# A change to a kernel

A Trainium2 kernel in raw Bass. Each change is traced through the code before it is run; then its result is given, and at the end why.

## The inputs

From the reference program:

~~~python
kernel_name = 'mk_sandwich_d2_jaxref_r4_1eff1b'
~~~

The reference program's inputs, by name, type and shape:

~~~text
L0_attn_x: float32 [8, 1024, 256]
L0_attn_Wq1: float32 [256, 256]
L0_attn_Wq2: float32 [256, 256]
L0_attn_Wk1: float32 [256, 256]
L0_attn_Wk2: float32 [256, 256]
L0_attn_Wv: float32 [256, 512]
L0_attn_Wo: float32 [512, 256]
L0_attn_lq1: float32 [16, 16]
L0_attn_lk1: float32 [16, 16]
L0_attn_lq2: float32 [16, 16]
L0_attn_lk2: float32 [16, 16]
L0_ffn_W1: float32 [1024, 256]
L0_ffn_b1: float32 [1024]
L0_ffn_W2: float32 [256, 1024]
L0_ffn_b2: float32 [256]
L1_attn_W1: float32 [256, 512]
L1_attn_b1: float32 [512]
L1_attn_W2: float32 [256, 256]
L1_attn_b2: float32 [256]
L1_attn_conv_shared_weight: float32 [16, 15]
L1_ffn_gate_w: float32 [16, 256]
L1_ffn_gate_b: float32 [16]
L1_ffn_We1: float32 [16, 256, 128]
L1_ffn_be1: float32 [16, 128]
L1_ffn_We2: float32 [16, 128, 256]
L1_ffn_be2: float32 [16, 256]
L1_ffn_We3: float32 [16, 256, 128]
L1_ffn_be3: float32 [16, 128]
L1_ffn_ws1: float32 [256, 256]
L1_ffn_bs1: float32 [256]
L1_ffn_ws2: float32 [256, 256]
L1_ffn_bs2: float32 [256]
L1_ffn_ws3: float32 [256, 256]
L1_ffn_bs3: float32 [256]
~~~

## The kernel

This version passes the check below. Parts that the changes do not touch are left out, as marked.

~~~python
import math
from contextlib import ExitStack
import concourse.bass as bass
from concourse import mybir
F32, BF16, U32, F32R = mybir.dt.float32, mybir.dt.bfloat16, mybir.dt.uint32, mybir.dt.float32r
ALU, ACT, AX = mybir.AluOpType, mybir.ActivationFunctionType, mybir.AxisListType
P = 128
B, S, E = 8, 1024, 256
H, D = 16, 16
VD = 2 * D
VC = VD
VO = VD + 1
EC = E // P
GT = 4
GN = GT * P
G = B * S // GN
GB = S // GN
SB = S // P
MATS = 4
# ... lines 20 to 23 left out
NE, NG, INTER, NSH = 16, 4, 128, 2
NX = NE + NSH
EPG = NE // NG
TT = 2 * P
EPS = 1e-5
LAM_INIT = 0.8 - 0.6 * math.exp(-0.3 * (12 - 1))
MASKED = -1e30
BIG = 1e30
class Chain:
    def __init__(self, eng, sem, per_turn=0):
        self.eng, self.sem, self.per, self.base, self.n = eng, sem, per_turn, 0, 0
    def turn(self, g):
        assert self.n in (0, self.per), (self.n, self.per)
        self.base, self.n = g * self.per, 0
    def mark(self, ins):
        ins.then_inc(self.sem, 1)
        self.n += 1
    def wait(self):
        self.eng.wait_ge(self.sem, self.base + self.n)
    def link(self, ins):
        self.mark(ins)
        self.wait()
# ... lines 46 to 69 left out
class Mem:
    def __init__(self, nc, ctx, tag):
        self.nc, self.ctx, self.tag, self.own = nc, ctx, tag, []
    def sb(self, name, shape, dt=F32):
        return self.ctx.enter_context(self.nc.sbuf_tensor(f"{self.tag}_{name}", shape, dt))
    def ps(self, name, shape=(P, 512)):
        return self.ctx.enter_context(self.nc.psum_tensor(f"{self.tag}_{name}", list(shape), F32))
    def sem(self, name):
        self.own.append(self.nc.semaphore(f"{self.tag}_{name}").__enter__())
        return self.own[-1]
# ... lines 80 to 96 left out
def bcast(ap, shape):
    return ap.to_broadcast(shape)
# ... lines 99 to 220 left out
def project(nc, I, C, x_in, parts, values):
# ... lines 222 to 224 left out
    with ExitStack() as ctx:
# ... lines 226 to 229 left out
        stats, mv, var, rstd = m.sb("stats", [P, GT, 6]), m.sb("mv", [P, GT, 2]), m.sb("var", [P, GT]), m.sb("rstd", [P, GT])
# ... lines 231 to 233 left out
        TQ = 4
# ... lines 235 to 237 left out
        tp = [m.ps(f"tp{i}") for i in range(2)]
# ... lines 239 to 268 left out
        def _(pool):
# ... lines 270 to 272 left out
                nc.gpsimd.tensor_tensor(rstd[:], var[:], C["neghalf"][:, 0:GT], ALU.pow).then_inc(rstd_ready, 1)
            def ternary(n, q):
                w, exact = (C[k][:].rearrange("p c n -> p (c n)")[:, q * TW:(q + 1) * TW] for k in (("w1t", "w1r"), ("w2t", "w2r"))[n])
                done = Chain(pool, tern_steps)
# ... lines 277 to 365 left out
        def _(pe):
            def transposes(g):
                pe.wait_ge(xn_ready, g + 1)
                if g:
                    pe.wait_ge(xl_ready, g * EC)
                for c in range(EC):
                    for t in range(GT):
                        ins = nc.tensor.transpose(tp[c][:, t * P:(t + 1) * P], xn[:, t, c * P:(c + 1) * P], C["ident"][:])
                    ins.then_inc(tp_ready, 1)
# ... lines 375 to 401 left out
def attend(nc, I, C, parts, values, heads):
    PARTS6 = [(0, 0), (0, 1), (1, 0), (1, 1), (0, 2), (2, 0)]
    KR = len(PARTS6) * D
    SL = 4
    T = B * H // 2
    HB = GN // P
# ... lines 408 to 413 stand in the diff
    NST = NGR * len(BLOCKS)
    DIAG = [g for g, (half, j, off) in enumerate(GROUPS) if j >= HB * half]
    SUMS = [HB * 2, NGR]
    ITEMS = [(a, mp, i, c) for a in range(2) for mp in range(2) for k in range(HB)
             for i, c in ((HB + k, 0), (k, 0), (HB + k, 1))]
    NI = len(ITEMS)
    NM = 4 * SB
    RING = [("max", n) for n in range(NI)]
    for before, step in ((35, ("turn", 0)), (6, ("rows", 0)), (4, ("turn", 1))):
        RING.insert(before, step)
    RING_AT = [20, 22, 22, 22, 24, 25, 25, 26, 28, 29, 30, 31, 33, 34, 34, 37, 37, 37, 39, 39, 40, 41, 42, 42, 46, 47,
# ... lines 425 to 441 stand in the diff
    with ExitStack() as ctx:
        m = Mem(nc, ctx, "att")
        ops = m.sb("ops", [KR + 3, SL, 2, MATS, S], BF16)
        va = m.sb("va", [P, SL, 2, SB, VC])
        pr = m.sb("p", [P, R, 4, GN])
        mcol = m.sb("mcol", [P, 2, 2, NM])
        mneg = m.sb("mneg", [NM, 2, P])
        mpart = m.sb("mpart", [NM, 3, P], BF16)
# ... lines 450 to 468 stand in the diff
        block = ctx.enter_context(nc.Block())
        @block.sync
# ... lines 471 to 476 stand in the diff
                sp.dma_start(va[:, s].rearrange("p a t v -> p a (t v)"), vd[t]).then_inc(loaded[s], 16)
            def place(t, s):
                sp.wait_ge(mp_ready, t + 1)
                for k in range(3):
                    for a in range(2):
# ... lines 482 to 496 stand in the diff
                    load(t + 3, (t + 3) % SL)
                if t + 1 < T:
                    place(t + 1, (t + 1) % SL)
# ... lines 500 to 509 stand in the diff
                a, mp, i, c = ITEMS[n]
                k, s = RING_NO["max", t, n], t % SL
                if k >= NB:
                    pe.wait_ge(ring_read, k - NB + 1)
                w, diag = min(GN, (i + 1) * P - c * GN), i // HB == c
                ins = nc.tensor.matmul(ring[k % NB][:, 0:w], ops[0:KR, s, a, mp, i * P:(i + 1) * P],
                                       ops[0:KR, s, a, 2 + mp, c * GN:c * GN + w], start=True, stop=not diag)
                if diag:
                    ins = nc.tensor.matmul(ring[k % NB][:, w - P:w], C["identb"][:], C["mask"][:], start=False, stop=True)
                ins.then_inc(ring_ready, 1)
            def max_rows(t):
                k = RING_NO["rows", t, 0]
                pe.wait_ge(max_joined, t + 1)
                pe.wait_ge(ring_read, k - NB + 1)
                nc.tensor.transpose(ring[k % NB][0:NM, 0:P], mcol[:, t % 2, 0], C["ident"][:]).then_inc(ring_ready, 1)
            def turn_sums(t, x):
                k = RING_NO["turn", t, x]
                pe.wait_ge(o_copied, 2 * t + x + 1)
                pe.wait_ge(ring_read, k - NB + 1)
                for b in range(HB):
                    ins = nc.tensor.transpose(ring[k % NB][:, b * P:(b + 1) * P], ot[:, x, b * P:(b + 1) * P], C["ident"][:])
                ins.then_inc(ring_ready, 1)
            def scores(t, n):
                (half, j, off), (a, mp), s = GROUPS[n // 4], BLOCKS[n % 4], t % SL
                if t * NST + n >= NS:
                    pe.wait_ge(exp_done, t * NST + n - NS + 1)
                nc.tensor.matmul(stp[(t * NST + n) % NS][:, off:GN], ops[:, s, a, 2 + mp, j * P:(j + 1) * P],
                                 ops[:, s, a, mp, half * GN + off:(half + 1) * GN], start=True, stop=True).then_inc(st_ready, 1)
            def pv(t, g):
                half, j, off = GROUPS[g]
                if j == 0 and (t or not half):
                    pe.wait_ge(o_copied, 2 * t + 1 - half)
                pe.wait_ge(exp_done, t * NST + 4 * g + 4)
                if g in DIAG:
                    pe.wait_ge(masked, t * len(DIAG) + DIAG.index(g) + 1)
                for b, (a, mp) in enumerate(BLOCKS):
                    row = b * VC
                    ins = nc.tensor.matmul(op[row:row + VC, off:GN], va[:, t % SL, a, j, :], pr[:, g % R, b, off:GN],
                                           start=(j == 0), stop=(j == HB * (half + 1) - 1), tile_position=(0, row))
                ins.then_inc(pv_done, 1)
            pe.wait_ge(loaded[0], LOADS)
# ... lines 551 to 566 stand in the diff
                            if PV_AT[g] == late * NST + n and 0 <= t - late < T:
# ... lines 568 to 574 stand in the diff
                                elif kind == "rows":
                                    max_rows(pair)
                                else:
                                    turn_sums(pair, x)
        @block.scalar
        def _(act):
            def copy_o(t, x):
                act.wait_ge(pv_done, t * NGR + SUMS[x])
# ... lines 583 to 588 stand in the diff
                    off = GROUPS[g][2]
                    if t < T:
                        if b == 0 and t * NGR + g >= R:
                            act.wait_ge(pv_done, t * NGR + g - R + 1)
                        act.wait_ge(st_ready, t * NST + n + 1)
                        act.activation(pr[:, g % R, b, off:GN], stp[(t * NST + n) % NS][:, off:GN], ACT.Exp, scale=SCALE).then_inc(exp_done, 1)
                    for x in range(2):
                        late, at_ = divmod(COPY_AT[x], NST)
                        if n == at_ and 0 <= t - late < T:
# ... lines 598 to 631 stand in the diff
                        d = pr[:, g % R, :, off:off + P]
                        pool.affine_select(out=d, in_=d, compare_op=ALU.is_ge, fill=0.0, base=0,
                                           pattern=[[0, 4], [1, P]], channel_multiplier=-1).then_inc(masked, 1)
        @block.vector
        def _(v):
            mc, nch = Chain(v, mp_steps, 3), Chain(v, norm_steps, 2)
            def reduce_item(t, n):
                a, mp, i, c = ITEMS[n]
                k, col = RING_NO["max", t, n], (2 * a + mp) * SB + i
                v.wait_ge(ring_ready, k + 1)
                v.tensor_reduce(mcol[:, t % 2, c, col:col + 1], ring[k % NB][:, 0:min(GN, (i + 1) * P - c * GN)],
                                AX.X, ALU.max).then_inc(ring_read, 1)
                if n == NI - 1:
                    join_chunks(t, k)
            def join_chunks(t, k):
                v.wait_ge(ring_read, k + 1)
                one, two = (mcol[:, t % 2, c].rearrange("p (h i) -> p h i", i=SB)[:, :, HB:SB] for c in range(2))
                v.tensor_tensor(one, one, two, ALU.max).then_inc(max_joined, 1)
            def max_parts(t):
# ... lines 651 to 655 left out
                v.tensor_scalar(mneg[:, 0], ring[k % NB][0:NM, 0:P], -1.0, None, ALU.mult).then_inc(ring_read, 1)
                v.wait_ge(ring_read, k + 1)
# ... lines 658 to 663 left out
            def norm(t, x):
# ... lines 665 to 667 left out
                if k >= 2:
                    v.wait_ge(joined, 2 * (k - 1))
                if k:
                    v.wait_ge(ring_read, RING_NO["turn", t - 1 + x, 1 - x] + 1)
                o = ring[no % NB][:].rearrange("p (b m w) -> p b m w", b=HB, m=4)
                nch.link(v.reciprocal(rl[:], o[:, :, :, VR]))
                lam = C["neglam"][:, 2 * t:2 * t + 2]
                nch.link(v.tensor_tensor(rl[:, :, 1:4:2], rl[:, :, 1:4:2], bcast(lam.unsqueeze(1), [P, HB, 2]), ALU.mult))
                v.tensor_tensor(o12[:, k % 2], o[:, :, :, 0:VR], bcast(rl[:].unsqueeze(3), [P, HB, 4, VR]), ALU.mult).then_inc(ring_read, 1)
# ... lines 677 to 685 stand in the diff
                        if kind == "max":
                            reduce_item(pair, x)
                        elif kind == "rows":
                            max_parts(pair)
                        else:
                            norm(pair, x)
class Power:
    def __init__(self, C, before):
        self.asked, self.told, self.C, self.before = C["var_ready"], C["rstd_ready"], C, before
    def request(self, ins):
        ins.then_inc(self.asked, 1)
    def receive(self, v, k):
        v.wait_ge(self.told, self.before + k + 1)
    def ask(self, v, ins, k):
        self.request(ins)
        self.receive(v, k)
    def serve(self, nc, pool, var, rstd, k):
# ... lines 703 to 711 stand in the diff
    order = [(g, c) for g in range(2) for c in range(HC)] + [(0, HC + c) for c in range(EC)]
    for g in range(G):
        order += [(g + 2, c) for c in range(HC) if g + 2 < G] + [(g + 1, HC + c) for c in range(EC) if g + 1 < G]
    before = {one: n for n, one in enumerate(order)}
    last = {}
    for n, (g, c) in enumerate(order):
        last[g, c] = max([k for k in range(n) if order[k][1] % 2 == c % 2], default=None)
    return order, before, last
def merge_and_ffn(nc, I, C, heads, x_in, x_out):
    HC = H * VD // P
# ... lines 722 to 732 stand in the diff
        yn, yb, yf, xo = m.sb("yn", [P, GT, E]), m.sb("yb", [P, GT, E]), m.sb("yf", [P, GT, E]), m.sb("xo", [P, 2, GT, E])
        stats, mv = m.sb("stats", [P, 3, GT, 6]), m.sb("mv", [P, 3, GT, 2])
# ... lines 735 to 750 stand in the diff
        block = ctx.enter_context(nc.Block())
# ... lines 752 to 758 stand in the diff
                sp.wait_ge(out_ready, g + 1)
                sp.dma_start(at(og, g), xo[:, g % 2]).then_inc(x_stored[g % 2], 16)
            for g in range(2):
# ... lines 762 to 774 stand in the diff
                if g + 4 < G:
                    sp.wait_ge(x1_ready, g + 3)
                    load_x(g + 4)
            store(G - 1)
            for r in range(2):
                sp.wait_ge(x_stored[r], 16 * G // 2)
# ... lines 781 to 791 stand in the diff
            def bank_free(g, c):
                was = last[g, c]
                if was is None:
                    return
                pe.wait_ge(tp_copied, was + 1)
                if chunks[was][1] >= HC:
# ... lines 798 to 807 stand in the diff
                if g and t % 2 == 0:
                    pe.wait_ge(ya_read, 4 * (g - 1) + 2 * (t // 2) + 2)
                for c in range(HC):
                    ins = nc.tensor.matmul(ya[t // 2][:, t % 2 * E:(t % 2 + 1) * E], mt[:, c, t * P:(t + 1) * P],
                                           C["wo"][:, c], start=(c == 0), stop=(c == HC - 1))
                ins.then_inc(ya_ready, 1)
            def turn_x(g):
                pe.wait_ge(xn_ready, g + 1)
                for c in range(EC):
                    bank_free(g, HC + c)
                    for t in range(GT):
                        ins = nc.tensor.transpose(tp[c % 2][:, t * P:(t + 1) * P], xn[:, g % 2, t, c * P:(c + 1) * P], C["ident"][:])
                    ins.then_inc(tp_ready, 1)
# ... lines 821 to 846 left out
            for g in range(G):
# ... lines 848 to 856 left out
                        turn_x(g + 1)
                for t in range(GT):
# ... lines 859 to 869 stand in the diff
            def x_group(g):
                for c in range(EC):
                    act.wait_ge(tp_ready, turned(g, HC + c))
                    act.activation(xt[:, g % 2, c].bitcast(F32R), tp[c % 2][:], ACT.Copy).then_inc(tp_copied, 1)
            def scaled(dst, src, n, t):
                return act.activation(dst, src, ACT.Identity, bias=nmr[:, n, t:t + 1], scale=rstd[:, n, t:t + 1])
            def norm_merged(g):
                act.wait_ge(ya_scale, g + 1)
                if g:
                    act.wait_ge(x1_ready, g)
                for t in range(GT):
                    scaled(yn[:, t], ya[t // 2][:, t % 2 * E:(t % 2 + 1) * E], 0, t).then_inc(ya_read, 1)
            def norm_x(g):
                act.wait_ge(x1_scale, g + 1)
                if g >= 2:
                    act.wait_ge(tp_ready, turned(g - 2, NTP - 1))
                for t in range(GT):
                    ins = scaled(xn[:, g % 2, t], x1[:, g % 3, t], 1, t)
                ins.then_inc(xn_ready, 1)
# ... lines 889 to 895 left out
            def gelu(g, n):
                act.wait_ge(hid_ready, g * FM + n + 1)
                if g:
# ... lines 899 to 916 stand in the diff
                    if ahead and n in (0, 2):
                        merged(g + 2, n)
                        merged(g + 2, n + 1)
                    gelu(g, n)
                    if n == 3 and g + 1 < G:
                        norm_x(g + 1)
                    if n == 4 and g:
# ... lines 924 to 952 stand in the diff
            def scales(n, k, ready):
                power.receive(v, k)
                v.scalar_tensor_tensor(out=nmr[:, n], in0=mv[:, n, :, 0], scalar=-1.0, in1=rstd[:, n], op0=ALU.mult, op1=ALU.mult).then_inc(ready, 1)
            def merged_stats(g):
                v.wait_ge(ya_ready, (g + 1) * GT)
                spread(0, lambda t: ya[t // 2][:, t % 2 * E:(t % 2 + 1) * E])
            def merged_add(g):
                v.wait_ge(ya_read, 4 * (g + 1))
# ... lines 961 to 963 left out
                v.tensor_tensor(x1[:, g % 3], xs[:, g % 2], yn[:], ALU.add).then_inc(x1_ready, 1)
                v.wait_ge(x1_ready, g + 1)
                spread(1, lambda t: x1[:, g % 3, t])
            def x_low(g):
                for c in range(EC):
                    v.wait_ge(tp_copied, turned(g, HC + c))
                    v.tensor_tensor(xl[:, g % 2, c].bitcast(F32R), tp[c % 2][:], xt[:, g % 2, c], ALU.subtract).then_inc(xl_ready, 1)
# ... lines 971 to 973 left out
            def finish_stats(g):
                if g:
                    v.wait_ge(yf_ready, g)
                for n in range(2):
                    v.wait_ge(yo_ready, g * GT + 2 * n + 2)
                    v.tensor_tensor(yb[:, 2 * n:2 * n + 2], yo[n][:].rearrange("p (t e) -> p t e", t=2),
                                    bcast(C["b2"][:].unsqueeze(1), [P, 2, E]), ALU.add).then_inc(yo_read, 1)
# ... lines 981 to 985 left out
                    v.wait_ge(x_stored[g % 2], 16 * (g // 2))
                v.tensor_tensor(xo[:, g % 2], x1[:, g % 3], yf[:], ALU.add).then_inc(out_ready, 1)
# ... lines 988 to 1015 stand in the diff
                    low_part(g, n)
                if g + 1 < G:
                    x_low(g + 1)
                low_part(g, 5)
                low_part(g, 6)
                if g:
                    finish(g - 1)
# ... lines 1023 to 1030 stand in the diff
            finish_stats(G - 1)
            scales(2, nth["c", G - 1], y_scale)
            finish(G - 1)
def convolve(nc, I, C, x_in, x_out):
# ... lines 1035 to 1040 left out
    with ExitStack() as ctx:
# ... lines 1042 to 1051 left out
        stats, mv, var, rstd = m.sb("stats", [P, SB, 6]), m.sb("mv", [P, SB, 2]), m.sb("var", [P, SB]), m.sb("rstd", [P, SB])
        tap, yo = [m.ps(f"tap{i}") for i in range(NTL)], [m.ps(f"yo{i}") for i in range(2)]
        ap, gpp = m.ps("a"), m.ps("g")
        tp = [ap, gpp]
        x_loaded, x_stored = m.sems("x_loaded", 2), m.sems("x_stored", 2)
        (edges, in_stats, tap_done, out_stats, xn_ready, tp_ready, tp_copied, a_ready, g_ready, sig_done, glu_done,
# ... lines 1058 to 1064 stand in the diff
        @block.sync
        def _(sp):
            def body(b, i, r, left):
# ... lines 1068 to 1077 left out
            for dst, src, sem in expert_weights(I, C):
                sp.dma_start(dst, src).then_inc(sem, 16)
            turns(sp, B, 2, body)
            for r in range(2):
                sp.wait_ge(x_stored[r], 16 * (B // 2 + 1))
# ... lines 1083 to 1091 left out
        def _(pe):
            pe.wait_ge(C["s_conv"], 64)
            pe.wait_ge(edges, 2 + EC * NT)
            def gates(b):
                pe.wait_ge(xn_ready, b + 1)
                wait_pos(pe, glu_done, b * NTL)
                wait_pos(pe, sig_done, b * NTL)
                for n, (c, h) in enumerate(TILES):
                    wait_pos(pe, tp_copied, b * NTL + n - 1)
                    for t in range(GT):
                        ins = nc.tensor.transpose(tp[n % 2][:, t * P:(t + 1) * P], xn[:, h * GT + t, c * P:(c + 1) * P], C["ident"][:])
                    ins.then_inc(tp_ready, 1)
                pe.wait_ge(tp_copied, (b + 1) * NTL)
# ... lines 1105 to 1156 left out
                    v.tensor_scalar(dg[:, c, k], C["ident"][:], C["filt"][:, c, k:k + 1], None, ALU.mult).then_inc(edges, 1)
# ... lines 1158 to 1230 left out
def experts(nc, I, C, x_in, x_out):
    NT2 = (2 * B * S + NE * (TT - 1)) // TT
    REG = B * S + TT
    DUMP = NE * REG
    LEAST = 2 * B * S // TT
    NDUMP = NT2 - LEAST
    SPARE = DUMP - LEAST * TT
    TQ = TT // P
    XB = 4
    RW = E + XB
    XN, YB = 4, 3
    W3, W2, BE2, BI = 2 * INTER, 4 * INTER, 4 * INTER + E, 4 * INTER + 2 * E
    rows = nc.dram_tensor("moe_rows", (DUMP + NDUMP * TT, RW), F32, kind="Internal").ap()
    outs = nc.dram_tensor("moe_outs", (2 * B * S + XB * TT, E), F32, kind="Internal").ap()
    with ExitStack() as ctx:
        m = Mem(nc, ctx, "moe")
        sh = m.sb("sh", [P, G, GT, E])
        work = m.sb("work", [P, 2 * GT * E + XN * 2 * GT * RW + 2 * EC * GN + 4 * GN])
# ... lines 1249 to 1261 left out
        yo, sg, hg = second.take("r t e", r=XB, t=TQ, e=E), second.take("r n", r=2, n=TT), second.take("r n", r=2, n=TT)
# ... lines 1263 to 1268 left out
        stats, mv, var, rstd = m.sb("stats", [P, GT, 6]), m.sb("mv", [P, GT, 2]), m.sb("var", [P, GT]), m.sb("rstd", [P, 2, GT])
# ... lines 1270 to 1278 left out
        pos, base = m.sb("pos", [P, GT, NE]), m.sb("base", [P, NE])
# ... lines 1280 to 1283 left out
        steps, tile_no = m.sb("steps", [P, B * S // TT]), m.sb("tile_no", [P, 1])
# ... lines 1285 to 1291 left out
        tp, rt, ct, h1, h3 = bank[0:2], bank[2], bank[3], bank[4:6], bank[6:8]
# ... lines 1293 to 1296 left out
        (consts, own_steps, scale_ready, xn_ready, tp_ready, xt_ready, lg_ready, lg_shift, exp_done, weighed, sel_ready, cum_ready, slots_ready,
         h1_ready, h3_ready, silu_done, h_done, y_ready, sh_ready, zeros_stored, tab_ready, tabt_ready, rows_ready, w13_ready,
         xgt_ready, tx_ready, hx_ready, sx_done, gx_done, yx_ready, yo_ready, ids_set, ids_ready, yn_ready, out_ready) = (m.sem(n) for n in (
            "consts", "own_steps", "scale_ready", "xn_ready", "tp_ready", "xt_ready", "lg_ready", "lg_shift", "exp_done", "weighed", "sel_ready",
# ... lines 1301 to 1307 stand in the diff
        yin = outs[0:2 * B * S].rearrange("(g t p k) e -> g p t k e", p=P, t=GT, k=2)
        og = x_out.rearrange("(g t p) e -> g p t e", p=P, t=GT)
        block = ctx.enter_context(nc.Block())
        @block.sync
        def _(sp):
# ... lines 1313 to 1323 left out
            for n in range(NDUMP):
                sp.dma_start(rows[DUMP + n * TT:DUMP + (n + 1) * TT].rearrange("(p t) e -> p (t e)", t=TQ), zero[:].rearrange("p t e -> p (t e)")).then_inc(zeros_stored, 16)
            for g in range(G - 2):
                sp.wait_ge(xn_ready, 2 * g + 2)
# ... lines 1328 to 1353 left out
        def _(pool):
            pool.memset(zero[:, :, 0:E], 0.0).then_inc(consts, 1)
            pool.iota(zero[:, :, E:RW], [[1, TQ], [TT, XB]], base=2 * B * S, channel_multiplier=TQ, allow_small_or_imprecise_dtypes=True).then_inc(consts, 1)
# ... lines 1357 to 1359 left out
            pool.iota(rev[:], [[-1, NE]], base=NE, channel_multiplier=0, allow_small_or_imprecise_dtypes=True).then_inc(consts, 1)
# ... lines 1361 to 1411 left out
        def _(pe):
# ... lines 1413 to 1419 left out
                        ins = nc.tensor.transpose(tp[c][:, t * P:(t + 1) * P], xn[:, g % XN, 0, t, c * P:(c + 1) * P], C["ident"][:])
# ... lines 1421 to 1472 left out
                ins = nc.tensor.matmul(tp[0][0:1, n * P:n * P + NT2], tab[0:NT2, n:n + 1], C["ident"][0:NT2, 0:NT2], start=True, stop=True)
# ... lines 1474 to 1476 left out
            def turn(i):
# ... lines 1478 to 1482 left out
                        ins = nc.tensor.transpose(tx[i % 2][:, c * TT + t * P:c * TT + (t + 1) * P], xg[:, i % XB, t, c * P:(c + 1) * P], C["ident"][:])
# ... lines 1484 to 1516 left out
        def _(act):
# ... lines 1518 to 1528 left out
            def normal(g):
# ... lines 1530 to 1532 left out
                for k in range(2):
                    for t in range(GT):
                        ins = act.activation(xn[:, g % XN, k, t, 0:E], xs[:, g % 2, t], ACT.Identity, bias=nmr[:, g % 2, t:t + 1],
                                             scale=rstd[:, g % 2, t:t + 1])
# ... lines 1537 to 1588 left out
        def _(v):
# ... lines 1590 to 1658 left out
            def keep(g):
# ... lines 1660 to 1719 left out
            def biased(i, one):
# ... lines 1721 to 1723 left out
                v.tensor_tensor(yo[:, i % XB], yx[i % 2][:].rearrange("p (t e) -> p t e", t=TQ),
                                bcast(part_of(one, BE2, BE2 + E).unsqueeze(1), [P, TQ, E]), ALU.add).then_inc(yo_ready, 1)
# ... lines 1726 to 1762 left out
def program(nc, I, out):
    with ExitStack() as ctx:
        m = Mem(nc, ctx, "c")
        C = {
            "filt": m.sb("filt", [P, EC, K]), "neglam": m.sb("neglam", [P, B * H]),
            "ident": m.sb("ident", [P, P]), "fold": m.sb("fold", [P, 2 * VO]),
            "thr": m.sb("thr", [P, 2, 2]), "identb": m.sb("identb", [P, P], BF16), "mask": m.sb("mask", [P, P], BF16),
            "tri_g": m.sb("tri_g", [P, NG, NG]), "neghalf": m.sb("neghalf", [P, H * GT]),
            "s_qkv": m.sem("s_qkv"), "s_ffn": m.sem("s_ffn"), "s_conv": m.sem("s_conv"), "s_moe": m.sem("s_moe"), "go": m.sem("go"),
            "var_ready": m.sem("var_ready"), "rstd_ready": m.sem("rstd_ready"),
            "sw": m.sb("sw", [P, NSH, 2 * EC * INTER + E]),
            "xb1": m.sb("xb1", [P, NX]), "xb3": m.sb("xb3", [P, NX]), "bs2": m.sb("bs2", [P, E]),
            "gw": m.sb("gw", [P, EC, NE]), "gb": m.sb("gb", [P, GT, NE]),
# ... lines 1776 to 1782 stand in the diff
            ffn = Mem(nc, until_ffn, "f")
            C["wo"], C["b1"], C["b2"] = ffn.sb("wo", [P, H * VD // P, E]), ffn.sb("b1", [P, FM]), ffn.sb("b2", [P, E])
# ... lines 1785 to 1836 left out
~~~

## The check

Each version is built for the chip and then run in the instruction-level simulator with its race detector on. The run must end, and the outputs must be finite and agree with the reference within bounds. A version can fail by a data race, a semaphore race, a deadlock, NaN or inf, wrong values, a read of memory that it has not written, or a refusal by the build. The simulator fills memory that was never written with NaN and refuses most reads of bytes that still belong to an earlier tile.

## Change 1, to the kernel above

~~~diff
--- before.py
+++ after.py
@@ -408,6 +408,7 @@
     SCALE = 1.0 / math.sqrt(D)
     VR = VC - 1
     R, NB, NS = 6, 4, 3
+    FIRST_BY_SP = 3
     GROUPS = [(half, j, max(0, j - HB * half) * P) for half in (1, 0) for j in range(HB * (half + 1))]
     NGR = len(GROUPS)
     BLOCKS = [(a, mp) for a in range(2) for mp in range(2)]
@@ -425,17 +426,16 @@
                47, 47, 48, 49, 49, 50, 51, 52, 53, 53, 54, 55, 55, 57, 59, 60, 60, 60, 61, 61, 64, 65, 65, 67, 67]
     PV_AT = [10, 10, 15, 21, 27, 27, 35, 35, 38, 44, 48, 48]
     COPY_AT = [35, 48]
-    JOIN_BEFORE = {0: 0, 2: 1}
+    SCALE_AT = 2
     def ring_step(t, k):
         kind, n = RING[k]
         pair = {"max": t + 2, "rows": t + 1, "turn": t - n}[kind]
-        return (kind, pair, n) if 0 <= pair < T else None
+        return (kind, pair, n) if 0 <= pair < T and (kind, t) != ("rows", -1) else None
     RING_NO = {}
     for n in range(NI):
         RING_NO["max", 0, n] = n
-        RING_NO["max", 1, n] = NI + 1 + n
     RING_NO["rows", 0, 0] = NI
-    for t in range(T + 1):
+    for t in range(-1, T + 1):
         for k in range(len(RING)):
             if ring_step(t, k):
                 RING_NO.setdefault(ring_step(t, k), len(RING_NO))
@@ -450,19 +450,21 @@
         ot = m.sb("ot", [P, 2, GN])
         rl = m.sb("rl", [P, HB, 4])
         o12 = m.sb("o12", [P, 2, HB, 4, VR])
-        ofin = m.sb("ofin", [P, 2, 2, SB, VD])
-        osum = m.sb("osum", [P, 2, HB, VC // 2])
+        ofin = m.sb("ofin", [P, 2, SB, 2, VD])
+        od = m.sb("od", [P, 2, 2, HB, VD])
+        osum = m.sb("osum", [P, 2, 2, HB, VC // 2])
+        orms = m.sb("orms", [P, 2, HB])
         ring = [m.ps(f"ring{i}") for i in range(NB)]
         stp = [m.ps(f"st{i}") for i in range(NS)]
         op = m.ps("pv")
         loaded, max_placed, o_stored = m.sems("loaded", SL), m.sems("max_placed", SL), m.sems("o_stored", 2)
         (ones_set, ring_ready, ring_read, max_joined, mp_steps, mp_ready, st_ready, exp_done, masked, pv_done, o_copied,
-         norm_steps, joined, summed, negated, head_ready) = (m.sem(n) for n in (
+         norm_steps, joined, summed, scaled, head_ready) = (m.sem(n) for n in (
              "ones_set", "ring_ready", "ring_read", "max_joined", "mp_steps", "mp_ready", "st_ready", "exp_done", "masked",
-             "pv_done", "o_copied", "norm_steps", "joined", "summed", "negated", "head_ready"))
+             "pv_done", "o_copied", "norm_steps", "joined", "summed", "scaled", "head_ready"))
         pd = parts.rearrange("k m (t a d) n -> t k d a m n", d=D, a=2)
         vd = values.rearrange("(t a) p n -> t p a n", a=2)
-        hd = heads.rearrange("(t a) p n -> t p a n", a=2)
+        hd = heads.rearrange("(b c) p (s h n) -> b h p c s n", c=GB, s=GT, h=H // 2)
         LOADS = 16 * (2 * len(PARTS6) * 2 + 1)
         PLACED = 16 * 6
         ctx.callback(cleared, nc, m)
@@ -471,6 +473,8 @@
         def _(sp):
             def load(t, s):
                 for n, (a, b) in enumerate(PARTS6):
+                    if t == 0 and n >= FIRST_BY_SP:
+                        continue
                     for side, part in ((0, a), (2, b)):
                         for mat in range(side, side + 2):
                             sp.dma_start(ops[n * D:(n + 1) * D, s, :, mat, :], pd[t, part, :, :, mat]).then_inc(loaded[s], 16)
@@ -482,15 +486,16 @@
                         sp.dma_start(ops[KR + k:KR + k + 1, s, a, 0:2, :], mpart[a * NM // 2:(a + 1) * NM // 2, k, :]).then_inc(max_placed[s], 16)
             def store(t, q):
                 sp.wait_ge(head_ready, 2 * (t + 1))
-                sp.dma_start(hd[t], ofin[:, q].rearrange("p a b v -> p a (b v)")).then_inc(o_stored[q], 16)
+                for c in range(GB):
+                    sp.dma_start(hd[t // (H // 2), t % (H // 2), :, c], ofin[:, q, c * GT:(c + 1) * GT].rearrange("p s a v -> p s (a v)")).then_inc(o_stored[q], 16)
             later = later_weights(I, C)
             for t in range(3):
                 load(t, t)
             sp.wait_ge(ones_set, 1)
             place(0, 0)
             for t in range(T):
-                if t >= 2:
-                    store(t - 2, t % 2)
+                if t >= 3:
+                    store(t - 3, (t - 3) % 2)
                 if t + 3 < T:
                     if t:
                         sp.wait_ge(pv_done, t * NGR)
@@ -500,10 +505,10 @@
                 if t < SL:
                     for dst, src, sem in later[t::SL]:
                         sp.dma_start(dst, src).then_inc(sem, 16)
-            for t in (T - 2, T - 1):
+            for t in (T - 3, T - 2, T - 1):
                 store(t, t % 2)
             for r in range(2):
-                sp.wait_ge(o_stored[r], 16 * (T // 2))
+                sp.wait_ge(o_stored[r], 16 * GB * (T // 2))
         @block.tensor
         def _(pe):
             def max_item(t, n):
@@ -551,16 +556,13 @@
             for n in range(NI):
                 max_item(0, n)
             max_rows(0)
-            pe.wait_ge(loaded[1], LOADS)
-            for n in range(NI):
-                max_item(1, n)
-            for t in range(T + 1):
-                if t < T:
+            for t in range(-1, T + 1):
+                if 0 <= t < T:
                     pe.wait_ge(max_placed[t % SL], PLACED * (t // SL + 1))
                 if t + 2 < T:
                     pe.wait_ge(loaded[(t + 2) % SL], LOADS * ((t + 2) // SL + 1))
                 for n in range(NST):
-                    if t < T:
+                    if 0 <= t < T:
                         scores(t, n)
                     for late in (1, 0):
                         for g in range(NGR):
@@ -568,7 +570,7 @@
                                 pv(t - late, g)
                     for late in (1, 0):
                         for k in range(len(RING)):
-                            if RING_AT[k] == late * NST + n and t >= late and ring_step(t - late, k):
+                            if RING_AT[k] == late * NST + n and t >= late - 1 and ring_step(t - late, k):
                                 kind, pair, x = ring_step(t - late, k)
                                 if kind == "max":
                                     max_item(pair, x)
@@ -583,6 +585,10 @@
                 if t:
                     act.wait_ge(ring_read, RING_NO["turn", t - 1, x] + 1)
                 act.activation(ot[:, x], op[:], ACT.Copy).then_inc(o_copied, 1)
+            for n in range(FIRST_BY_SP, len(PARTS6)):
+                for side in (0, 2):
+                    for mat in range(side, side + 2):
+                        act.dma_start(ops[n * D:(n + 1) * D, 0, :, mat, :], pd[0, PARTS6[n][side // 2], :, :, mat]).then_inc(loaded[0], 16)
             for t in range(T + 1):
                 for n in range(NST):
                     g, b = n // 4, n % 4
@@ -598,34 +604,45 @@
                             copy_o(t - late, x)
         @block.gpsimd
         def _(pool):
-            def join(t, x):
+            done = Chain(pool, summed)
+            steps = Chain(pool, scaled)
+            def add_up(t, x):
+                k = 2 * t + x
+                pool.wait_ge(ring_read, RING_NO["turn", t, x] + 1)
+                both = o12[:, k % 2].rearrange("p b (a m) w -> p a b m w", a=2)
+                for a in range(2):
+                    pool.tensor_tensor(od[:, 0, a, :, 0:VR], both[:, a, :, 0], both[:, a, :, 1], ALU.add).then_inc(joined, 1)
+                pool.wait_ge(joined, 2 * k + 2)
+                done.link(pool.tensor_tensor(od[:, 1, :, :, 0:VR], od[:, 0, :, :, 0:VR], od[:, 0, :, :, 0:VR], ALU.mult))
+                done.mark(pool.tensor_copy(osum[:, :, :, :, VR // 2:], od[:, :, :, :, VR // 2:VR // 2 + 1]))
+                done.link(pool.tensor_tensor(osum[:, :, :, :, 0:VR // 2], od[:, :, :, :, 0:VR // 2], od[:, :, :, :, VR // 2 + 1:VR], ALU.add))
+                for w in (8, 4, 2, 1):
+                    done.link(pool.tensor_tensor(osum[:, :, :, :, 0:w], osum[:, :, :, :, 0:w], osum[:, :, :, :, w:2 * w], ALU.add))
+            def scale(t, x):
                 k, q, half = 2 * t + x, t % 2, 1 - x
-                pool.wait_ge(ring_read, RING_NO["turn", t, x] + 1)
                 if t >= 2:
-                    pool.wait_ge(o_stored[q], 16 * (t // 2))
-                both = o12[:, k % 2].rearrange("p b (a m) w -> p a b m w", a=2)
-                here = ofin[:, q, :, half * HB:(half + 1) * HB]
-                for a in range(2):
-                    pool.tensor_tensor(here[:, a, :, 0:VR], both[:, a, :, 0], both[:, a, :, 1], ALU.add).then_inc(joined, 1)
-                pool.wait_ge(joined, 2 * k + 2)
-                if k:
-                    pool.wait_ge(head_ready, k)
-                more = Chain(pool, summed)
-                more.base = 5 * k
-                pool.tensor_copy(osum[:, :, :, VR // 2:], here[:, :, :, VR // 2:VR // 2 + 1]).then_inc(summed, 1)
-                more.n += 1
-                more.link(pool.tensor_tensor(osum[:, :, :, 0:VR // 2], here[:, :, :, 0:VR // 2], here[:, :, :, VR // 2 + 1:VR], ALU.add))
-                for w in (8, 4, 2):
-                    more.link(pool.tensor_tensor(osum[:, :, :, 0:w], osum[:, :, :, 0:w], osum[:, :, :, w:2 * w], ALU.add))
-                pool.tensor_scalar(osum[:, :, :, 0:2], osum[:, :, :, 0:2], -1.0, None, ALU.mult).then_inc(negated, 1)
-                pool.wait_ge(negated, k + 1)
-                pool.tensor_tensor(here[:, :, :, VR:], osum[:, :, :, 0:1], osum[:, :, :, 1:2], ALU.add).then_inc(head_ready, 1)
+                    pool.wait_ge(o_stored[q], 16 * GB * (t // 2))
+                total, square = osum[:, 0, :, :, 0], osum[:, 1, :, :, 0]
+                keep = 1.0 / (1.0 - LAM_INIT) ** 2
+                steps.mark(pool.tensor_scalar(od[:, 0, :, :, VR], total, -1.0, None, ALU.mult))
+                steps.link(pool.tensor_tensor(orms[:], total, total, ALU.mult))
+                steps.link(pool.tensor_tensor(orms[:], orms[:], square, ALU.add))
+                steps.link(pool.tensor_scalar(orms[:], orms[:], keep / VD, keep * EPS, ALU.mult, ALU.add))
+                steps.link(pool.tensor_tensor(orms[:], orms[:], C["neghalf"][:, 0:2 * HB].rearrange("p (a b) -> p a b", a=2), ALU.pow))
+                pool.tensor_tensor(ofin[:, q, half * HB:(half + 1) * HB].rearrange("p b a v -> p a b v"), od[:, 0], bcast(orms[:].unsqueeze(3), [P, 2, HB, VD]),
+                                   ALU.mult).then_inc(head_ready, 1)
+                pool.wait_ge(head_ready, k + 1)
             pool.memset(ops[KR:KR + 3, :, :, 2:4, :].rearrange("p s a m n -> p (s a) (m n)"), 1.0).then_inc(ones_set, 1)
             pool.wait_ge(ones_set, 1)
-            for t in range(T + 1):
+            for t in range(T + 2):
                 for n, g in enumerate(DIAG):
-                    if t and n in JOIN_BEFORE:
-                        join(t - 1, JOIN_BEFORE[n])
+                    if n == 0 and t >= 2:
+                        add_up(t - 2, 1)
+                        scale(t - 2, 1)
+                    if n == 0 and 1 <= t <= T:
+                        add_up(t - 1, 0)
+                    if n == SCALE_AT and 1 <= t <= T:
+                        scale(t - 1, 0)
                     if t < T:
                         off = GROUPS[g][2]
                         pool.wait_ge(exp_done, t * NST + 4 * g + 4)
@@ -677,9 +694,7 @@
             for n in range(NI):
                 reduce_item(0, n)
             max_parts(0)
-            for n in range(NI):
-                reduce_item(1, n)
-            for t in range(T + 1):
+            for t in range(-1, T + 1):
                 for k in range(len(RING)):
                     if ring_step(t, k):
                         kind, pair, x = ring_step(t, k)
@@ -703,9 +718,9 @@
         pool.wait_ge(self.asked, self.before + k + 1)
         nc.gpsimd.tensor_tensor(rstd, var, self.C["neghalf"][:, 0:var.shape[1]], ALU.pow).then_inc(self.told, 1)
 def power_order():
-    order = ["h", "h", "a", "b", "h", "a", "b"]
+    order = ["a", "b", "a", "b"]
     for g in range(G):
-        order += ["c"] * (g > 0) + ["h"] * (g + 3 < G) + ["a", "b"] * (g + 2 < G)
+        order += ["c"] * (g > 0) + ["a", "b"] * (g + 2 < G)
     return order + ["c"]
 def turn_order():
     HC = H * VD // P
@@ -722,11 +737,9 @@
     NTP = HC + EC
     with ExitStack() as ctx:
         m = Mem(nc, ctx, "ffn")
-        os_ = m.sb("os", [P, 2, H, GT, VD])
+        os_ = m.sb("os", [P, 2, GT, H * VD])
         xs = m.sb("xs", [P, 2, GT, E])
-        sq = m.sb("sq", [P, H * GT, VD])
-        hv, hr = m.sb("hv", [P, H * GT]), m.sb("hr", [P, H * GT])
-        on, mt = m.sb("on", [P, GT, H * VD]), m.sb("mt", [P, HC, GN])
+        mt = m.sb("mt", [P, HC, GN])
         x1, xn = m.sb("x1", [P, 3, GT, E]), m.sb("xn", [P, 2, GT, E])
         xt, xl = m.sb("xt", [P, 2, EC, GN]), m.sb("xl", [P, 2, EC, GN])
         hf, ht, hl = m.sb("hf", [P, FM, GN]), m.sb("ht", [P, FM, GN]), m.sb("hl", [P, FM, GN])
@@ -735,16 +748,15 @@
         var, rstd, nmr = m.sb("var", [P, 3, GT]), m.sb("rstd", [P, 3, GT]), m.sb("nmr", [P, 3, GT])
         tp, hp, ya, yo = ([m.ps(f"{n}{i}") for i in range(2)] for n in ("tp", "hp", "ya", "yo"))
         h_loaded, x_loaded, x_stored = m.sems("h_loaded", 2), m.sems("x_loaded", 2), m.sems("x_stored", 2)
-        (own_steps, squared, summed, on_ready, tp_ready, tp_copied, ya_ready, ya_scale, ya_read, x1_ready, x1_scale, xn_ready,
+        (own_steps, tp_ready, tp_copied, ya_ready, ya_scale, ya_read, x1_ready, x1_scale, xn_ready,
          xl_ready, hid_ready, gelu_done, lo_ready, yo_ready, yo_read, y_scale, yf_ready, out_ready) = (m.sem(n) for n in (
-            "own_steps", "squared", "summed", "on_ready", "tp_ready", "tp_copied", "ya_ready", "ya_scale", "ya_read", "x1_ready", "x1_scale",
+            "own_steps", "tp_ready", "tp_copied", "ya_ready", "ya_scale", "ya_read", "x1_ready", "x1_scale",
             "xn_ready", "xl_ready", "hid_ready", "gelu_done", "lo_ready", "yo_ready", "yo_read", "y_scale", "yf_ready", "out_ready"))
         power = Power(C, 0)
         chunks, before, last = turn_order()
         def turned(g, c):
             return before[g, c] + 1
         w1r, w2r = C["w1r"], C["w2r"]
-        hg = heads.rearrange("(b h) p (c w) -> b c p h w", b=B, c=GB)
         xg = x_in.rearrange("(g t p) e -> g p t e", p=P, t=GT)
         og = x_out.rearrange("(g t p) e -> g p t e", p=P, t=GT)
         ctx.callback(cleared, nc, m)
@@ -752,7 +764,7 @@
         @block.sync
         def _(sp):
             def load_heads(g):
-                sp.dma_start(os_[:, g % 2].rearrange("p h t v -> p h (t v)"), hg[g // GB, g % GB]).then_inc(h_loaded[g % 2], 16)
+                sp.dma_start(os_[:, g % 2].rearrange("p t n -> p (t n)"), heads[g]).then_inc(h_loaded[g % 2], 16)
             def load_x(g):
                 sp.dma_start(xs[:, g % 2], at(xg, g)).then_inc(x_loaded[g % 2], 16)
             def store(g):
@@ -762,13 +774,13 @@
                 load_heads(g)
                 load_x(g)
             for g in range(2, 4):
-                sp.wait_ge(on_ready, g - 1)
+                sp.wait_ge(tp_ready, turned(g - 2, HC - 1))
                 load_heads(g)
                 sp.wait_ge(x1_ready, g - 1)
                 load_x(g)
             for g in range(G):
                 if g + 4 < G:
-                    sp.wait_ge(on_ready, g + 3)
+                    sp.wait_ge(tp_ready, turned(g + 2, HC - 1))
                     load_heads(g + 4)
                 if g:
                     store(g - 1)
@@ -781,11 +793,8 @@
         @block.gpsimd
         def _(pool):
             for k, work in enumerate(power_order()):
-                if work == "h":
-                    power.serve(nc, pool, hv[:], hr[:], k)
-                else:
-                    n = "abc".index(work)
-                    power.serve(nc, pool, var[:, n], rstd[:, n], k)
+                n = "abc".index(work)
+                power.serve(nc, pool, var[:, n], rstd[:, n], k)
         @block.tensor
         def _(pe):
             pe.wait_ge(C["s_ffn"], 48)
@@ -798,10 +807,10 @@
                     pe.wait_ge(xl_ready, chunks[was][0] * EC + chunks[was][1] - HC + 1)
             def turn_heads(g, c):
                 if c == 0:
-                    pe.wait_ge(on_ready, g + 1)
+                    pe.wait_ge(h_loaded[g % 2], 16 * (g // 2 + 1))
                 bank_free(g, c)
                 for t in range(GT):
-                    ins = nc.tensor.transpose(tp[c % 2][:, t * P:(t + 1) * P], on[:, t, c * P:(c + 1) * P], C["ident"][:])
+                    ins = nc.tensor.transpose(tp[c % 2][:, t * P:(t + 1) * P], os_[:, g % 2, t, c * P:(c + 1) * P], C["ident"][:])
                 ins.then_inc(tp_ready, 1)
             def merge(g, t):
                 pe.wait_ge(tp_copied, turned(g, HC - 1))
@@ -859,11 +868,6 @@
                     down(g, t)
         @block.scalar
         def _(act):
-            def square(g):
-                act.wait_ge(h_loaded[g % 2], 16 * (g // 2 + 1))
-                if g:
-                    act.wait_ge(summed, g)
-                act.activation(sq[:], os_[:, g % 2].rearrange("p h t v -> p (h t) v"), ACT.Square).then_inc(squared, 1)
             def merged(g, c):
                 act.wait_ge(tp_ready, turned(g, c))
                 act.activation(mt[:, c], tp[c % 2][:], ACT.Copy).then_inc(tp_copied, 1)
@@ -899,18 +903,14 @@
                     act.wait_ge(lo_ready, (g - 1) * FM + n + 1)
                 act.activation(hf[:, n], hp[n % 2][:], ACT.Gelu, bias=C["b1"][:, n:n + 1])
                 act.activation(ht[:, n].bitcast(F32R), hp[n % 2][:], ACT.Gelu, bias=C["b1"][:, n:n + 1]).then_inc(gelu_done, 1)
-            square(0)
             for c in range(HC):
                 merged(0, c)
-            square(1)
+            for c in range(HC):
+                merged(1, c)
             norm_merged(0)
             norm_x(0)
-            for c in range(HC):
-                merged(1, c)
-            square(2)
+            x_group(0)
             norm_merged(1)
-            x_group(0)
-            square(3)
             for g in range(G):
                 ahead = g + 2 < G
                 for n in range(FM):
@@ -924,29 +924,12 @@
                         norm_out(g - 1)
                     if n == 4 and g + 1 < G:
                         x_group(g + 1)
-                if g + 4 < G:
-                    square(g + 4)
                 if ahead:
                     norm_merged(g + 2)
             norm_out(G - 1)
         @block.vector
         def _(v):
             own = Chain(v, own_steps)
-            def head_sum(g):
-                v.wait_ge(squared, g + 1)
-                v.tensor_reduce(hv[:], sq[:], AX.X, ALU.add).then_inc(summed, 1)
-                v.wait_ge(summed, g + 1)
-                power.request(v.tensor_scalar(hv[:], hv[:], 1.0 / VD, EPS, ALU.mult, ALU.add))
-            def head_norm(g, k):
-                power.receive(v, k)
-                own.link(v.tensor_scalar(hr[:], hr[:], 1.0 - LAM_INIT, None, ALU.mult))
-                if g:
-                    v.wait_ge(tp_ready, turned(g - 1, HC - 1))
-                dst = on[:].rearrange("p t (h v) -> p h t v", h=H)
-                hrv = hr[:].rearrange("p (h t) -> p h t", h=H)
-                for t in range(GT):
-                    ins = v.tensor_tensor(dst[:, :, t], os_[:, g % 2, :, t], bcast(hrv[:, :, t:t + 1], [P, H, VD]), ALU.mult)
-                ins.then_inc(on_ready, 1)
             def spread(n, src):
                 mean_var(v, own, C["go"], src, stats[:, n], mv[:, n], GT)
                 power.request(v.tensor_scalar(var[:, n], mv[:, n, :, 1], EPS, None, ALU.add))
@@ -988,28 +971,20 @@
             nth = {}
             for k, work in enumerate(power_order()):
                 nth[work, power_order()[:k].count(work)] = k
-            head_sum(0)
-            head_norm(0, nth["h", 0])
-            head_sum(1)
             merged_stats(0)
-            head_norm(1, nth["h", 1])
             scales(0, nth["a", 0], ya_scale)
             merged_add(0)
             scales(1, nth["b", 0], x1_scale)
-            head_sum(2)
             merged_stats(1)
-            head_norm(2, nth["h", 2])
             scales(0, nth["a", 1], ya_scale)
+            x_low(0)
             merged_add(1)
-            x_low(0)
             for g in range(G):
                 ahead = g + 2 < G
                 if g + 1 < G:
                     scales(1, nth["b", g + 1], x1_scale)
                 if g:
                     finish_stats(g - 1)
-                if g + 3 < G:
-                    head_sum(g + 3)
                 if g:
                     scales(2, nth["c", g - 1], y_scale)
                 for n in range(5):
@@ -1023,8 +998,6 @@
                 low_part(g, 7)
                 if ahead:
                     merged_stats(g + 2)
-                if g + 3 < G:
-                    head_norm(g + 3, nth["h", g + 3])
                 if ahead:
                     scales(0, nth["a", g + 2], ya_scale)
                     merged_add(g + 2)
@@ -1058,7 +1031,7 @@
          taps_ready, taps_read, acc_ready, yo_ready, yo_read, out_ready) = (m.sem(n) for n in (
              "edges", "in_stats", "tap_done", "out_stats", "xn_ready", "tp_ready", "tp_copied", "a_ready", "g_ready", "sig_done",
              "glu_done", "taps_ready", "taps_read", "acc_ready", "yo_ready", "yo_read", "out_ready"))
-        power = Power(C, 4 * G)
+        power = Power(C, 3 * G)
         xg = x_in.rearrange("(b t p) e -> b p t e", p=P, t=SB)
         og = x_out.rearrange("(b t p) e -> b p t e", p=P, t=SB)
         block = ctx.enter_context(nc.Block())
@@ -1301,7 +1274,7 @@
             "cum_ready", "slots_ready", "h1_ready", "h3_ready", "silu_done", "h_done", "y_ready", "sh_ready", "zeros_stored",
             "tab_ready", "tabt_ready", "rows_ready", "w13_ready", "xgt_ready", "tx_ready", "hx_ready", "sx_done", "gx_done",
             "yx_ready", "yo_ready", "ids_set", "ids_ready", "yn_ready", "out_ready"))
-        power = Power(C, 4 * G + 2 * B)
+        power = Power(C, 3 * G + 2 * B)
         xw, sw = C["xw"], C["sw"]
         NC = 13
         xg_in = x_in.rearrange("(g t p) e -> g p t e", p=P, t=GT)
@@ -1776,7 +1749,7 @@
         }
         parts = nc.dram_tensor("parts", (3, MATS, B * E, S), BF16, kind="Internal").ap()
         values = nc.dram_tensor("values", (B * H, P, SB * VC), F32, kind="Internal").ap()
-        heads = nc.dram_tensor("heads", (B * H, P, SB * VD), F32, kind="Internal").ap()
+        heads = nc.dram_tensor("heads", (B * GB, P, GT * H * VD), F32, kind="Internal").ap()
         x2 = nc.dram_tensor("x2", (B * S, E), F32, kind="Internal").ap()
         x3 = nc.dram_tensor("x3", (B * S, E), F32, kind="Internal").ap()
         with ExitStack() as until_ffn:
~~~

### Trace

1. Diff in order.
- `FIRST_BY_SP = 3`; `JOIN_BEFORE` becomes `SCALE_AT`.
- `ring_step` gains a guard. `RING_NO` is built from t = -1.
- `ofin` is re-laid. `od`, `orms` and semaphore `scaled` are added, and `osum` grows. `negated` goes.
- `hd` takes a new layout; store is two DMAs and one trip later.
- PE and vector ring loops start at -1.
- Scalar issues 12 loads for t=0.
- Pool `join` is split into `add_up` and `scale`, which now also does the head RMS.
- `power_order` loses "h". FFN loses `sq`, `hv`, `hr`, `on` and three semaphores. `os_` is transposed straight by PE.
- FFN scalar and vector orders are altered; Power bases become `3 * G`; `heads` is reshaped.

2. Does `loaded[0]` reach LOADS? LOADS = 16*(24+1) = 400. SP issues n=0..2, 3*4 = 12 loads, plus `va`; scalar issues n=3..5, 12 more. The total is 25*16 = 400. Scalar uses `PARTS6[n][side // 2]`, giving a for side 0 and b for side 2, as in `load`. The only wait is for the full 400. The next increments come from load(4) after `pv_done >= 12`, so they cannot mix.

3. Ring numbering. HB=4, NI=48, NGR=12, NST=48, T=64. Numbers 0..47 are max pair 0, 48 is rows 0. At t=-1, "max" gives pair 1, "rows" is excluded and "turn" gives a negative pair. So max pair 1 gets 49..96, the old numbers NI+1+n. The vector loop walks the same order.

4. Does PE issue that order? At t=-1, late=0 passes `t >= late - 1`, late=1 does not (ring -2 would wrongly give pair 0). At t=0, late=1 issues ring -1's remainder at n = 0..19 (RING_AT 48..67), and ring 0 begins at n=20. `loaded[1]` is awaited at t=-1 and `loaded[2]` at t=0. `scores` and `pv` stay guarded. At t=0 PE waits `max_placed[0]`; SP's `place(0, 0)` needs only max_parts(0), which vector runs before ring -1. No cycle.

5. `mcol` slots: pair 1 writes slot 1, pair 2 slot 0 after rows 0 (number 48) has been transposed. A ring_ready for a later item implies that transpose ended, since matmuls complete in program order. Rows(1) is ring 0 index 7, before pair 3 rewrites slot 1.

6. Pool order, by hand. t=1: add_up k=0, scale k=0 at n=2. t=2: add_up 1, scale 1, add_up 2, then scale 2. At t=T+1=65, add_up and scale of (63,1). Thus k ascends, and `joined >= 2k+2` and `head_ready >= k+1` are exact. `od`, `osum` and `orms` are single, but every scale ends with `pool.wait_ge(head_ready, k + 1)` before the next add_up.

7. Could pool's new order lock vector? norm(k) waits `joined >= 2(k-1)`, i.e. add_up(k-2). norm(t,1) needs add_up(t-1,1), at pool trip t+1, n=0, which itself needs turn(t-1,1) from PE trip t, n=24. Add_up(t,0) in that same place needs turn(t,0) at PE trip t+1, n=7; the first mask of trip t+1 is needed at PV_AT[4]=27. PE gets past n=7 first: scores there need exponentials of g=1, whose `pr` slot needs a group 7 `pv` of the previous trip. No cycle appears.

8. Chains. `done` is cumulative from base 0: square link, copy mark, add link, four width links, 7 per k. The copy and add write disjoint columns 15 and 0..14, and the link waits for both. `steps` marks the VR write and the next link's count includes it.

9. Arithmetic. Columns 0..14 + 16..30 plus column 15 make 16 columns; widths 8, 4, 2, 1 leave the total. The last output column is -total, its square total². orms = (keep*(sum/32 + EPS))^-0.5 with keep = 1/(1-LAM_INIT)², which equals (1-LAM_INIT) times the RMS reciprocal, replacing the removed `head_norm`. `od[:, 1, ..., VR]` is never read.

10. Operand legality: `osum[:, :, :, :, 0:w]` has four free dims on a tensor_tensor, whose layout is three 3-D patterns per the Trainium skill's page on DVE scalar operands. The first three dims are contiguous in steps (256, 128... in `od`: 256, 128, 32; in `osum`: 128, 64, 16).
With HB=4, 4*32=128 and 2*128=256, so they fold into one dim of 16 rows; `osum` likewise. The pattern is expressible in two free dims. Whether the builder folds it is not printed; this stays a risk. The final multiply has three free dims (a, b, v).

11. Store. `hd[b, h, :, c]` is [P, 4, 64]; the source `p s (a v)` is [P, 4, 64]. Column = s*512 + head*32 + v, matching `os_[P, 2, GT, 512]`. `o_stored` gets 32 per store; scale(63) waits 32*31 after t=1..61, which store(61) completes in the tail. scale(t,0), at pool trip t+1, waits for store(t-2) at SP trip t+1, which needs only head_ready 2(t-1). SP gets there after place(t+1), produced in PE trip t. The end waits 32*32. All counts agree.

12. FFN Power. Order: a b a b; g=0: a b; g=1: c a b; and so on, then a final c. The total is 4 + 28 + 16 = 48 = 3*16. Vector requests: stats 0, add 0, stats 1, add 1, then c before a, b in each trip. Bases 3G and 3G+2B follow.

13. `os_` reuse: removed with `on` went `h_loaded` on scalar; PE now has `pe.wait_ge(h_loaded[g % 2], 16 * (g // 2 + 1))`. SP reloads after `tp_ready >= turned(g-2, HC-1)`: 4 for g=2, 8 for g=3. All four chunks are read by then. The DMA `heads[g]` is [P, 2048] on both sides.

14. `mt` is single. Scalar now runs `merged(1, c)` straight after `merged(0, c)`, where norm_merged(0) once stood between. Could it overwrite `mt` under merge(0)? It waits `tp_ready >= turned(1, c)`; that covers merge(0) if PE issues merge(0) before turn_heads(1). PE's prologue is left out. The old scalar order forces (1,2) and (1,3) after merge(0), since their banks need merged(1,0) and merged(1,1) copied. No fault is shown.

15. Scalar's tp_copied order is (0,*), (1,*), (0,x), equal to `turn_order`. x_group(0) needs turn_x(0), which needs norm_x(0), earlier on scalar. Vector's x_low(0) stands after scales for a1; scalar is not waiting on it. merged_add(1) waits ya_read 8 from norm_merged(1), which has its scales. rstd slot 0 is overwritten only after `ya_read >= 4`. Loop trips merely drop head work; nothing else leaned on it.

16. Space: attend gains about 2.6 KB per partition and FFN loses about 16 KB; the total is not formable. Both semaphore name lists match in count.

17. Every traced count, layout and cycle closes. The riskiest new access is the early `merged(1, c)` write into `mt`, whose closing line is the `tp_ready` wait together with an unprinted PE order; second is the four-dim `osum` operand, which folds. The forecast is a pass.

Verdict before the run: it passes the check (chance of passing: 80 in 100).

### Result

The version passed the check. It also gave the right result on a Trainium2 chip.

## Why change 1 passed

A near version deadlocked:

~~~text
DeadlockException: Deadlock detected!
simulate(): machine quiescent with 34 timeline(s) still parked — deadlock:
  core 0 I-53610: parked on SemWait { wait: SyncWait { sync_type: semaphore, id: 237, ant_name: Some("moe_xn_ready"), wait_mode: sem_ge_imm, wait_value: Some(2), wait_reg: None }, receive_overhead_ns: 0 }
  core 0 I-55211: parked on SemWait { wait: SyncWait { sync_type: semaphore, id: 105, ant_name: Some("c_var_ready"), wait_mode: sem_ge_imm, wait_value: Some(81), wait_reg: None }, receive_overhead_ns: 35 }
[cut]
~~~

From that version to this one:

~~~diff
--- before.py
+++ after.py
@@ -1275,5 +1275,5 @@
             "tab_ready", "tabt_ready", "rows_ready", "w13_ready", "xgt_ready", "tx_ready", "hx_ready", "sx_done", "gx_done",
             "yx_ready", "yo_ready", "ids_set", "ids_ready", "yn_ready", "out_ready"))
-        power = Power(C, 4 * G + 2 * B)
+        power = Power(C, 3 * G + 2 * B)
         xw, sw = C["xw"], C["sw"]
         NC = 13
~~~

`Power` counts on one pair of semaphores, `C["var_ready"]` and `C["rstd_ready"]`, across three stages, so each base must equal all earlier requests. With G = 16, the old `power_order` held 16 each of "h", "a", "b" and "c": 64 = 4G. The new one holds 4 + 28 "a"/"b" and 16 "c": 48 = 3G. `convolve` therefore starts at `Power(C, 3 * G)`. Its 2B = 16 requests, the number its successor's base adds, bring the count to 64, and `experts` must use `Power(C, 3 * G + 2 * B)`.

The near version kept `4 * G + 2 * B` = 80 there. Its first `serve`, k = 0, waits `self.before + k + 1` = 81, exactly the parked value on `c_var_ready`. After 64 earlier requests the first own request makes only 65, and vector's matching `receive` needs a power result that Pool never computes. The normalised rows then never come, which is likely why another timeline is parked on `moe_xn_ready` at 2, the g = 0 value of `sp.wait_ge(xn_ready, 2 * g + 2)`. The message lists only part of the 34 timelines. The rule comes from the code and the message: a wait can pass only if the increments before it reach its value.

The trace in hindsight. The forecast was right. Step 12 decided it, though in brief: 4 + 28 + 16 = 48 = 3G, and both later bases follow; it did not spell out that a stale base of 80 would wait for 81. Step 14 rested on PE's left-out prologue: the pass leaves no race seen on `mt` in the simulator, and the chip run gave the right result, but the order itself remains unprinted. Step 10 left the builder's handling of the four-free-dim `osum` and `od` operands open; the result settles that they are accepted and compute correctly. Step 12 took the 2B requests of `convolve` from the base expression, since those lines are left out.

To carry over. When a change removes requests from a stage that shares a cumulative semaphore with later stages, recount that stage's requests and check the starting base of every later stage, not only the next one.
